# A change to a kernel

A Trainium2 kernel in Tile for eight cores. Each change is traced through the code before it is run; then its result is given, and at the end why.

## The inputs

From the reference program:

~~~python
kernel_name = 'mk_xattn_ffn_d1_seqx_r4_47affe'
~~~

The reference program's inputs, by name, type and shape, before any split over the cores:

~~~text
x: bfloat16 [16, 128, 512]
ctx_2048: bfloat16 [16, 128, 512]
L0_xattn_w: bfloat16 [512]
L0_xattn_u: bfloat16 [512]
L0_ffn_gate_w: bfloat16 [512, 16]
L0_ffn_gate_b: bfloat16 [16]
L0_ffn_ew1: bfloat16 [16, 512, 128]
L0_ffn_eb1: bfloat16 [16, 128]
L0_ffn_ew2: bfloat16 [16, 128, 512]
L0_ffn_eb2: bfloat16 [16, 512]
L0_ffn_sw1: bfloat16 [2, 512, 2048]
L0_ffn_sb1: bfloat16 [2, 2048]
L0_ffn_sw2: bfloat16 [2, 2048, 512]
L0_ffn_sb2: bfloat16 [2, 512]
~~~

## The kernel

This version passes the check below.

~~~python
import concourse.bass as bass
import concourse.tile as tile
from concourse import mybir
from concourse.masks import make_identity
from concourse.libnrt import (
    PhysicalAddress,
    get_dma_mask_from_physical,
    logical_to_physical_core_id,
)
FP = mybir.dt.float32
BF = mybir.dt.bfloat16
U32 = mybir.dt.uint32
ALU = mybir.AluOpType
AF = mybir.ActivationFunctionType
ET = mybir.EngineType
D = 512
E = 16
HS = 2048
T = 128
NB = 2
AHEAD = 2
EPS = 1e-5
def input_shard_spec():
    ax = ("core_a", "core_b", "hbm")
    return {"x": (ax, None, None), "ctx_2048": (ax, None, None)}
def kernel(tc: tile.TileContext, ins: dict, outs: list) -> None:
    nc = tc.nc
    out = outs[0][:]
    ins = {k: v[:] for k, v in ins.items()}
    groups = [list(range(8))]
    with (
        tc.sbuf_pool(name="const", bufs=1) as cp,
        tc.sbuf_pool(name="weights", bufs=1) as wp,
        tc.sbuf_pool(name="act", bufs=1) as ap,
        tc.sbuf_pool(name="hid", bufs=8) as hp,
        tc.psum_pool(name="tp", bufs=3) as tp,
        tc.psum_pool(name="hps", bufs=3) as hps,
        tc.psum_pool(name="accp", bufs=1) as accp,
    ):
        recv0 = cp.tile([128, 8, D], BF, name="recv0")
        recv1 = [cp.tile([128, 8, D // 2], BF, name=f"recv1{i}") for i in range(2)]
        with tc.collective(
            replica_groups=groups, shared_outs=[recv0[:], recv1[0][:], recv1[1][:]], sems=3
        ) as cc:
            body(tc, nc, ins, out, cp, wp, ap, hp, tp, hps, accp, recv0, recv1, cc)
def body(tc, nc, ins, out, cp, wp, ap, hp, tp, hps, accp, recv0, recv1, cc):
    V, A, G, S, P = nc.vector, nc.scalar, nc.gpsimd, nc.sync, nc.tensor
    TM = mybir.AxisListType.X
    def loads():
        t = {}
        t["x"] = [cp.tile([T, D], BF, name=f"x{b}") for b in range(NB)]
        t["c"] = [cp.tile([T, D], BF, name=f"c{b}") for b in range(NB)]
        S.dma_start(out=t["x"][0][:], in_=ins["x"][0])
        wu = cp.tile([128, 2, 4], BF, name="wu")
        A.dma_start(out=wu[:, 0, :], in_=ins["L0_xattn_w"].rearrange("(p c) -> p c", c=4))
        S.dma_start(out=t["x"][1][:], in_=ins["x"][1])
        S.dma_start(out=t["c"][0][:], in_=ins["ctx_2048"][0])
        A.dma_start(out=wu[:, 1, :], in_=ins["L0_xattn_u"].rearrange("(p c) -> p c", c=4))
        S.dma_start(out=t["c"][1][:], in_=ins["ctx_2048"][1])
        t["wu"] = wu
        bias_rows = cp.tile([48, 128], BF, name="bias_rows")
        gw = cp.tile([128, 4, E], BF, name="gw")
        b2 = cp.tile([128, D], BF, name="b2")
        G.memset(b2[:], 0.0)
        gb = cp.tile([1, E], BF, name="gb")
        t.update(bias_rows=bias_rows, gw=gw, b2=b2, gb=gb)
        w1 = [
            wp.tile([128, 4, 4, 128], BF, name=f"w1_{g}") for g in range(12)
        ]
        w2 = [wp.tile([128, 4, D], BF, name=f"w2_{g}") for g in range(12)]
        def load1(g):
            if g < 8:
                s, j = g // 4, g % 4
                S.dma_start(
                    out=w1[g][:].rearrange("p c j h -> p c (j h)"),
                    in_=ins["L0_ffn_sw1"][s, :, j * 512 : (j + 1) * 512].rearrange(
                        "(p c) h -> p c h", c=4
                    ),
                )
            else:
                e = (g - 8) * 4
                S.dma_start(
                    out=w1[g][:].rearrange("p e c h -> p e (c h)"),
                    in_=ins["L0_ffn_ew1"][e : e + 4].rearrange("e (p c) h -> p e (c h)", c=4),
                )
        def load2(g):
            if g < 8:
                s, j = g // 4, g % 4
                S.dma_start(
                    out=w2[g][:],
                    in_=ins["L0_ffn_sw2"][s, j * 512 : (j + 1) * 512, :].rearrange(
                        "(j p) d -> p j d", p=128
                    ),
                )
            else:
                e = (g - 8) * 4
                S.dma_start(
                    out=w2[g][:], in_=ins["L0_ffn_ew2"][e : e + 4].rearrange("e p d -> p e d")
                )
        for g in range(12):
            load1(g)
            if g == 0:
                S.dma_start(
                    out=gw[:], in_=ins["L0_ffn_gate_w"].rearrange("(p c) e -> p c e", c=4)
                )
                S.dma_start(out=gb[:], in_=ins["L0_ffn_gate_b"].unsqueeze(0))
                S.dma_start(out=b2[0:16, :], in_=ins["L0_ffn_eb2"])
                S.dma_start(out=b2[16:18, :], in_=ins["L0_ffn_sb2"])
            if g == 1:
                S.dma_start(
                    out=bias_rows[0:32, :],
                    in_=ins["L0_ffn_sb1"].rearrange("s (j p) -> (s j) p", p=128),
                )
                S.dma_start(out=bias_rows[32:48, :], in_=ins["L0_ffn_eb1"])
            if AHEAD <= g < 8:
                load2(g - AHEAD)
            elif g > 8:
                load2(g - AHEAD - 1)
        for g in range(12 - AHEAD - 1, 12):
            load2(g)
        t["w1"], t["w2"] = w1, w2
        return t
    def consts(t):
        k = {}
        idf = cp.tile([128, 128], FP, name="idf")
        make_identity(nc, idf[:])
        idb = cp.tile([128, 128], BF, name="idb")
        G.tensor_copy(out=idb[:], in_=idf[:])
        nhalf = cp.tile([128, 1], FP, name="nhalf")
        G.memset(nhalf[:], -0.5)
        eps = cp.tile([128, 1], FP, name="eps")
        G.memset(eps[:], EPS)
        nidf = cp.tile([128, 128], FP, name="nidf")
        G.tensor_scalar_mul(out=nidf[:], in0=idf[:], scalar1=-1.0)
        ones = cp.tile([128, T], FP, name="ones")
        V.memset(ones[:], 1.0)
        k.update(ones=ones, idf=idf, idb=idb, nhalf=nhalf, eps=eps, nidf=nidf)
        return k
    def consts1(t, k):
        wuf = cp.tile([128, 2, 4], FP, name="wuf")
        G.tensor_copy(out=wuf[:], in_=t["wu"][:])
        uw = cp.tile([128, 4], FP, name="uw")
        G.tensor_add(out=uw[:], in0=wuf[:, 0, :], in1=wuf[:, 1, :])
        nuw = cp.tile([128, 4], FP, name="nuw")
        G.tensor_scalar_mul(out=nuw[:], in0=uw[:], scalar1=-1.0)
        duw = cp.tile([128, 2, 128], FP, name="duw")
        for c in range(2):
            G.tensor_scalar_mul(out=duw[:, c, :], in0=k["idf"][:], scalar1=uw[:, 2 + c : 3 + c])
        oio = cp.tile([128, 130], FP, name="oio")
        G.memset(oio[:], 1.0)
        G.tensor_copy(out=oio[:, 1:129], in_=k["idf"][:])
        k.update(wuf=wuf, uw=uw, nuw=nuw, duw=duw, oio=oio)
    def consts2(k):
        ebase = cp.tile([128, E], FP, name="ebase")
        G.memset(ebase[:], 2.718281828459045)
        iot = cp.tile([128, E], FP, name="iot")
        G.iota(iot[:], pattern=[[1, E]], base=0, channel_multiplier=0,
               allow_small_or_imprecise_dtypes=True)
        ones1 = cp.tile([1, 128], BF, name="ones1")
        G.memset(ones1[:], 1.0)
        c18 = [cp.tile([128, T], BF, name=f"c18_{b}") for b in range(NB)]
        for b in range(NB):
            G.memset(c18[b][:], 0.0)
            G.memset(c18[b][0:32, :], 1.0)
        k.update(ebase=ebase, iot=iot, ones1=ones1, c18=c18)
    x1p, xT, xlo = [None] * NB, [None] * NB, [None] * NB
    class Wkv:
        def __init__(self, b):
            self.b = b
            n = f"_{b}"
            first = b == 0
            self.ob = ap.tile([128, 4, T + 1], FP, name="ob" + n)
            self.qp = [ap.tile([128, 2, 2 * T + 1], FP, name=f"qp{h}" + n) for h in range(2)]
            G.memset(self.ob[:, :, 0:1], 0.0 if first else -1e38)
            for h in range(2):
                G.memset(self.qp[h][:, :, 0:1], 0.0)
            self.rr = [ap.tile([128, 4, 2, T], FP, name=f"rr{h}" + n) for h in range(2)]
            if first:
                for h in range(2):
                    G.memset(self.rr[h][:, 0::2, :, 0:1], 0.0)
                    G.memset(self.rr[h][:, 1::2, :, 0:1], 1.0)
            self.gm = [
                ap.tile([128, 2, T], FP, name=f"gm{h}" + n) for h in range(1 if first else 2)
            ]
            self.ev = [ap.tile([128, 2, T], FP, name=f"ev{h}" + n) for h in range(2)]
            self.den = [ap.tile([128, 2, T], FP, name=f"den{h}" + n) for h in range(2)]
            self.num = [ap.tile([128, 2, T], FP, name=f"num{h}" + n) for h in range(2)]
            self.vT = ap.tile([128, 4, T], FP, name="vT" + n)
            self.kn = ap.tile([T, 4, 128], FP, name="kn" + n)
            self.mv = [ap.tile([128, 2], FP, name=f"mv{i}" + n) for i in range(2)]
            self.rs = [ap.tile([128, 1], FP, name=f"rs{i}" + n) for i in range(2)]
            self.st = ap.tile([128, 4, 6], FP, name="st" + n)
            self.x1 = cp.tile([T, 4, 128], FP, name="x1" + n)
            self.hi = cp.tile([128, 4, T], BF, name="xhi" + n)
            self.lo = cp.tile([128, 4, T], BF, name="xlo" + n)
            x1p[b], xT[b], xlo[b] = self.x1, self.hi, self.lo
            self.yps = []
        def rstd(self, i, act=False):
            if act:
                rs = self.rs[i][:]
                A.activation(out=rs, in_=self.mv[i][:, 1:2], func=AF.Ln, bias=K["eps"][:])
                A.activation(out=rs, in_=rs, func=AF.Exp, scale=-0.5)
                return
            V.tensor_scalar_add(out=self.mv[i][:, 1:2], in0=self.mv[i][:, 1:2], scalar1=EPS)
            G.tensor_tensor(out=self.rs[i][:], in0=self.mv[i][:, 1:2], in1=K["nhalf"][:], op=ALU.pow)
        def ln_stats(self):
            V.bn_stats(out=self.st[:, 0, :], in_=L["x"][self.b][:])
        def ln_aggr(self):
            V.bn_aggr(out=self.mv[0][:], in_=self.st[:, 0, :])
        def ln_bias(self):
            nm = self.xnm = ap.tile([T, 1], FP, name=f"xnm_{self.b}")
            G.tensor_scalar(
                out=nm[:], in0=self.mv[0][:, 0:1], scalar1=self.rs[0][:], scalar2=-1.0,
                op0=ALU.mult, op1=ALU.mult,
            )
        def ln_norm(self):
            xv = L["x"][self.b][:].rearrange("t (p c) -> t c p", c=4)
            for lo, hi in ((0, 1), (1, 2), (2, 4)):
                V.tensor_scalar(
                    out=self.kn[:, lo:hi], in0=xv[:, lo:hi],
                    scalar1=self.mv[0][:, 0:1], scalar2=self.rs[0][:],
                    op0=ALU.subtract, op1=ALU.mult,
                )
        def ln_norm_act(self, h):
            xv = L["x"][self.b][:].rearrange("t (p c) -> t c p", c=4)
            cs = slice(2 * h, 2 * h + 2)
            A.activation(
                out=self.kn[:, cs], in_=xv[:, cs], func=AF.Identity,
                bias=self.xnm[:], scale=self.rs[0][:],
            )
        def v_trans(self):
            vps = tp.tile([128, 4, T], BF, name="tp")
            cv = L["c"][self.b][:].rearrange("t (p c) -> t c p", c=4)
            for c in range(4):
                P.transpose(vps[:, c, :], cv[:, c, :], K["idb"][:])
            return vps
        def v_copy(self, vps):
            A.copy(out=self.vT[:], in_=vps[:])
        def k_trans(self):
            if self.b:
                kk = accp.tile([128, 4, T], FP, name="accB")
                self.k = [kk[:, c, :] for c in range(4)]
            else:
                k0 = hps.tile([128, T], FP, name="hps")
                k1 = hps.tile([128, T], FP, name="hps")
                k2 = tp.tile([128, 2, T], FP, name="tp")
                self.k = [k0[:], k1[:], k2[:, 0, :], k2[:, 1, :]]
                g0, g2 = self.gm[0], accp.tile([128, 2, T], FP, name="accB")
                self.g2 = g2
                self.g = [g0[:, 0, :], g0[:, 1, :], g2[:, 0, :], g2[:, 1, :]]
                for c in range(4):
                    P.transpose(self.k[c], self.kn[:, c, :], K["idf"][:])
                z = self.z = accp.tile([128, 2, T], FP, name="accA")
                self.g_start(2)
                for c in range(2):
                    P.matmul(
                        z[:, c, :], lhsT=self.kn[:, 2 + c, :], rhs=K["idf"][:],
                        start=(c == 0), stop=False,
                    )
                return
            for c in range(4):
                P.transpose(self.k[c], self.kn[:, c, :], K["idf"][:])
        def oscan(self, c):
            V.tensor_tensor_scan(
                out=self.ob[:, c, 1:], data0=self.k[c],
                data1=K["wuf"][:, 0, c : c + 1].to_broadcast([128, T]), initial=-1e38,
                op0=ALU.max, op1=ALU.add,
            )
        def gamma(self, c):
            V.tensor_sub(
                out=self.gm[c // 2][:, c % 2, :], in0=self.k[c], in1=self.ob[:, c, 0:T]
            )
        def relu_state(self, h):
            rr, gm = self.rr[h], self.gm[h]
            V.tensor_scalar(out=rr[:, 0], in0=gm[:], scalar1=0.0, scalar2=None, op0=ALU.max)
            V.tensor_scalar(out=rr[:, 1], in0=gm[:], scalar1=-1.0, scalar2=0.0, op0=ALU.mult, op1=ALU.max)
        def gamma_pe(self, c):
            P.matmul(
                self.g[c], lhsT=K["nidf"][:], rhs=self.ob[:, c, 0:T], start=False, stop=(c != 2)
            )
        def z_pe(self):
            for c in range(2):
                P.matmul(
                    self.z[:, c, :], lhsT=K["nidf"][:], rhs=self.ob[:, 2 + c, 0:T],
                    start=False, stop=(c == 1),
                )
        def z_uw(self):
            for c in range(2):
                P.matmul(
                    self.z[:, c, :], lhsT=K["duw"][:, c, :], rhs=K["ones"][:], start=False, stop=False
                )
        def exp_z(self):
            r = self.rr[1]
            A.activation(out=r[:, 3, :, 1:T], in_=self.z[:, :, 1:T], func=AF.Relu, scale=-1.0)
            A.activation(out=r[:, 2, :, 1:T], in_=self.z[:, :, 1:T], func=AF.Exp, scale=-1.0)
            A.activation(out=r[:, 3, :, 1:T], in_=r[:, 3, :, 1:T], func=AF.Exp, scale=-1.0)
        def g_start(self, c):
            P.matmul(
                self.g[c], lhsT=self.kn[:, c, :], rhs=K["idf"][:], start=(c != 3), stop=False
            )
        def exps(self, h, i, bias):
            sgn = -1.0 if i % 2 == 0 else 1.0
            for c in range(2):
                cc_ = 2 * h + c
                kw = {"bias": K["nuw" if i % 2 == 0 else "uw"][:, cc_ : cc_ + 1]} if bias else {}
                A.activation(
                    out=self.rr[h][:, i, c, 1:T], in_=self.g[cc_][:, 1:T], func=AF.Exp, scale=sgn, **kw
                )
        def exp_s(self, h):
            src = self.g2 if h else self.gm[0]
            for cs in ((slice(0, 2),) if h else (slice(0, 1), slice(1, 2))):
                for i, sgn in ((0, -1.0), (1, 1.0)):
                    A.activation(
                        out=self.rr[h][:, i, cs, 1:T], in_=src[:, cs, 1:T], func=AF.Exp, scale=sgn
                    )
        def cap(self, h, lo=0, hi=2):
            rr = self.rr[h]
            V.tensor_scalar_min(out=rr[:, lo:hi], in0=rr[:, lo:hi], scalar1=1.0)
        def capped(self, h, i, out, in1, op):
            V.scalar_tensor_tensor(
                out=out, in0=self.f(self.rr[h][:, i]), scalar=1.0, in1=in1, op0=ALU.min, op1=op
            )
        def relu_c(self):
            for c in range(2):
                G.tensor_scalar(
                    out=self.rr[0][:, 3, c, 1:T], in0=self.gm[0][:, c, 1:T],
                    scalar1=K["uw"][:, c : c + 1], scalar2=0.0, op0=ALU.add, op1=ALU.min,
                )
        def exp_c(self):
            r3 = self.rr[0][:, 3]
            A.activation(out=r3[:, :, 1:T], in_=r3[:, :, 1:T], func=AF.Exp)
        def ap0(self, h):
            self.capped(h, 2, self.f(self.ev[h][:]), self.qp[h][:, 1, 0 : 2 * T], ALU.mult)
        def cap_c(self, h, c):
            rr = self.rr[h]
            V.tensor_scalar_min(out=rr[:, 0:2, c], in0=rr[:, 0:2, c], scalar1=1.0)
        def scan_c(self, h, c):
            rr = self.rr[h]
            V.tensor_tensor_scan(
                out=self.qp[h][:, 0, 1 + c * T : 1 + c * T + T], data0=rr[:, 0, c], data1=rr[:, 1, c],
                initial=0.0, op0=ALU.mult, op1=ALU.add,
            )
        def aq_c(self, h, c):
            V.scalar_tensor_tensor(
                out=self.den[h][:, c], in0=self.rr[h][:, 2, c], scalar=1.0,
                in1=self.qp[h][:, 0, c * T : c * T + T], op0=ALU.min, op1=ALU.mult,
            )
        def ap_c(self, h, c):
            V.scalar_tensor_tensor(
                out=self.ev[h][:, c], in0=self.rr[h][:, 2, c], scalar=1.0,
                in1=self.qp[h][:, 1, c * T : c * T + T], op0=ALU.min, op1=ALU.mult,
            )
        def den_pe(self, h):
            d = hps.tile([128, 2 * T], FP, name="hps")
            P.matmul(d[:], lhsT=K["idf"][:], rhs=self.f(self.rr[h][:, 3]), start=True, stop=False)
            P.matmul(d[:], lhsT=K["idf"][:], rhs=self.f(self.den[h][:]), start=False, stop=True)
            r = self.f(self.den[h][:])
            A.activation(out=r, in_=d[:], func=AF.Ln)
            A.activation(out=r, in_=r, func=AF.Exp, scale=-1.0)
        def aq0(self, h):
            self.capped(h, 2, self.f(self.den[h][:]), self.qp[h][:, 0, 0 : 2 * T], ALU.mult)
        def den0(self, h):
            d = self.den[h]
            V.tensor_add(out=d[:], in0=d[:], in1=self.rr[h][:, 3])
        def wv0(self, h):
            G.tensor_mul(out=self.num[h][:], in0=self.rr[h][:, 3], in1=self.vT[:, 2 * h : 2 * h + 2])
        def wvr0(self, h):
            for c in range(2):
                G.tensor_mul(
                    out=self.num[h][:, c], in0=self.num[h][:, c], in1=self.den[h][:, c]
                )
        def ar0(self, h):
            r2 = self.f(self.rr[h][:, 2])
            self.capped(h, 2, r2, self.f(self.den[h][:]), ALU.mult)
        def arp0(self, h, cs):
            qv = self.qp[h][:, 1, 0 : 2 * T].rearrange("p (c t) -> p c t", c=2)
            V.tensor_mul(out=self.ev[h][:, cs], in0=self.rr[h][:, 2, cs], in1=qv[:, cs])
        def exp_state(self, h):
            A.activation(out=self.rr[h][:, 0:2], in_=self.rr[h][:, 0:2], func=AF.Exp, scale=-1.0)
        def relu_bonus(self, h, c):
            rr, gm = self.rr[h], self.gm[h]
            cc_ = 2 * h + c
            V.tensor_scalar(
                out=rr[:, 2, c, :], in0=gm[:, c, :], scalar1=K["uw"][:, cc_ : cc_ + 1],
                scalar2=0.0, op0=ALU.add, op1=ALU.max,
            )
            V.scalar_tensor_tensor(
                out=rr[:, 3, c, :], in0=rr[:, 2, c, :], scalar=K["uw"][:, cc_ : cc_ + 1],
                in1=gm[:, c, :], op0=ALU.subtract, op1=ALU.subtract,
            )
        def relu_pool(self, h):
            for c in range(2):
                cc_ = 2 * h + c
                G.tensor_scalar(
                    out=self.rr[h][:, 2, c, :], in0=self.gm[h][:, c, :],
                    scalar1=K["uw"][:, cc_ : cc_ + 1], scalar2=0.0, op0=ALU.add, op1=ALU.max,
                )
        def relu_act(self, h, which=(2, 3)):
            rr, gm = self.rr[h], self.gm[h]
            for i, sgn, bias in ((2, 1.0, "uw"), (3, -1.0, "nuw")):
                if i not in which:
                    continue
                for c in range(2):
                    cc_ = 2 * h + c
                    A.activation(
                        out=rr[:, i, c, :], in_=gm[:, c, :], func=AF.Relu, scale=sgn,
                        bias=K[bias][:, cc_ : cc_ + 1],
                    )
        def exp_bonus(self, h):
            rr = self.rr[h]
            A.activation(out=rr[:, 2:4], in_=rr[:, 2:4], func=AF.Exp, scale=-1.0)
        def pool_ev(self, h):
            G.tensor_mul(out=self.ev[h][:], in0=self.rr[h][:, 1], in1=self.vT[:, 2 * h : 2 * h + 2])
        def pool_wv(self, h):
            G.tensor_mul(out=self.num[h][:], in0=self.rr[h][:, 3], in1=self.vT[:, 2 * h : 2 * h + 2])
        def f(self, t):
            return t.rearrange("p c t -> p (c t)")
        def scan(self, h, i):
            rr = self.rr[h]
            d1 = rr[:, 1] if i == 0 else self.ev[h][:]
            V.tensor_tensor_scan(
                out=self.qp[h][:, i, 1:], data0=self.f(rr[:, 0]), data1=self.f(d1), initial=0.0,
                op0=ALU.mult, op1=ALU.add,
            )
        def aq(self, h):
            V.tensor_mul(
                out=self.f(self.den[h][:]), in0=self.f(self.rr[h][:, 2]), in1=self.qp[h][:, 0, 0 : 2 * T]
            )
        def den_(self, h, eng):
            rr = self.rr[h]
            d = self.den[h]
            eng.tensor_add(out=d[:], in0=d[:], in1=rr[:, 3])
        def recip(self, h, act):
            d = self.den[h]
            if act:
                A.activation(out=d[:], in_=d[:], func=AF.Ln)
                A.activation(out=d[:], in_=d[:], func=AF.Exp, scale=-1.0)
            else:
                V.reciprocal(out=d[:], in_=d[:])
        def ap(self, h):
            V.tensor_mul(
                out=self.f(self.ev[h][:]), in0=self.f(self.rr[h][:, 2]), in1=self.qp[h][:, 1, 0 : 2 * T]
            )
        def num_(self, h):
            self.ap(h)
            self.wvadd(h)
        def wvadd(self, h, cs=slice(0, 2), eng=V):
            eng.tensor_add(out=self.num[h][:, cs], in0=self.num[h][:, cs], in1=self.ev[h][:, cs])
        def y_pool(self, h):
            G.tensor_mul(out=self.num[h][:], in0=self.num[h][:], in1=self.den[h][:])
        def y_(self, h, cs=(0, 1)):
            for c in cs:
                V.tensor_mul(out=self.num[h][:, c], in0=self.num[h][:, c], in1=self.den[h][:, c])
        def x_add(self, h):
            y = tp.tile([T, 258], FP, name="tp")
            if not h:
                self.yt2 = []
            self.yt2.append(y)
            self.yps.append(y[:].rearrange("t (c p) -> t c p", c=2)[:, :, 0:128])
            xv = L["x"][self.b][:].rearrange("t (p c) -> t c p", c=4)
            P.matmul(y[:], lhsT=wz[:, 0:128], rhs=wz[:], start=True, stop=False)
            P.matmul(self.yps[h], lhsT=K["idb"][:], rhs=xv[:, 2 * h : 2 * h + 2], start=False, stop=False)
        def y_add(self, h, c, src, stop):
            oc, ic = (128, 0) if c else (0, 1)
            P.matmul(
                self.yt2[h][:, oc : oc + 129], lhsT=src[h][:, c, :], rhs=K["oio"][:, ic : ic + 129],
                start=False, stop=stop,
            )
        def stats2(self, h):
            for c in range(2):
                V.bn_stats(out=self.st[:, 2 * h + c, :], in_=self.yps[h][:, c, :])
        def y_x1(self, h, parts=(0, 1)):
            if 0 in parts:
                self.yt = tp.tile([T, 2, 128], FP, name="tp")
                for c in range(2):
                    P.transpose(self.yt[:, c, :], self.num[h][:, c, :], K["idf"][:])
            if 1 not in parts:
                return
            y = self.yt
            cs = slice(2 * h, 2 * h + 2)
            V.tensor_add(
                out=self.x1[:, cs], in0=y[:], in1=L["x"][self.b][:].rearrange("t (p c) -> t c p", c=4)[:, cs]
            )
            V.bn_stats(out=self.st[:, h, :], in_=self.x1[:, cs].rearrange("t c p -> t (c p)"))
            self.yps.append(self.x1[:, cs])
        def x1_copy(self, h):
            A.copy(out=self.x1[:, 2 * h : 2 * h + 2], in_=self.yps[h][:])
        def ln2(self, n, act=False):
            V.bn_aggr(out=self.mv[1][:], in_=self.st[:, 0:n].rearrange("t s x -> t (s x)"))
            self.rstd(1, act)
        def ln2_norm(self):
            mean, rs = self.mv[1][:, 0:1], self.rs[1][:]
            for h in range(2):
                V.tensor_scalar(
                    out=self.kn[:, 2 * h : 2 * h + 2], in0=self.yps[h][:],
                    scalar1=mean, scalar2=rs, op0=ALU.subtract, op1=ALU.mult,
                )
        def mean_first(self):
            self.mx = ap.tile([T, 1], FP, name="mx")
            self.nmx = ap.tile([T, 1], FP, name="nmx")
            V.tensor_scalar(
                out=self.mx[:], in0=self.yt2[0][:, 128:129], scalar1=1.0 / D,
                scalar2=self.mv[0][:, 0:1], op0=ALU.mult, op1=ALU.add,
            )
            G.tensor_scalar_mul(out=self.nmx[:], in0=self.mx[:], scalar1=-1.0)
        def center_first(self):
            n = f"_{self.b}"
            s23 = self.yt2[1][:, 128:129]
            mean = ap.tile([T, 1], FP, name="mean" + n)
            nm = ap.tile([T, 1], FP, name="nm" + n)
            self.xc = ap.tile([128, 4, T], BF, name="xc" + n)
            V.tensor_scalar(
                out=mean[:], in0=s23, scalar1=1.0 / D, scalar2=self.mx[:], op0=ALU.mult, op1=ALU.add
            )
            A.activation(out=nm[:], in_=s23, func=AF.Identity, scale=-1.0 / D, bias=self.nmx[:])
            for c in range(2):
                V.tensor_scalar(
                    out=self.kn[:, c], in0=self.yps[0][:, c, :], scalar1=mean[:], scalar2=None,
                    op0=ALU.subtract,
                )
            A.activation(out=self.kn[:, 2:4], in_=self.yps[1][:], func=AF.Identity, bias=nm[:])
            n0 = hps.tile([128, T], FP, name="hps")
            n1 = accp.tile([128, T], FP, name="accA")
            n2 = tp.tile([128, 2, T], FP, name="tp")
            self.nps = [n0[:], n1[:], n2[:, 0, :], n2[:, 1, :]]
            self.n2 = n2
            for c in range(4):
                P.transpose(self.nps[c], self.kn[:, c, :], K["idf"][:])
        def center_copy(self, c):
            V.tensor_copy(out=self.xc[:, c], in_=self.nps[c])
        def rstd_first(self):
            n = f"_{self.b}"
            var, rs = self.mv[1][:, 1:2], self.rs[1][:]
            rsb = ap.tile([T, 128], FP, name="rsb" + n)
            self.rsp = ap.tile([128, T], FP, name="rsp" + n)
            self.xn = ap.tile([128, 4, T], FP, name="xn" + n)
            self.rsb = rsb
            V.bn_aggr(out=self.mv[1][:], in_=self.st[:].rearrange("t s x -> t (s x)"))
            A.activation(out=rs, in_=var, func=AF.Ln, bias=K["eps"][:])
            A.activation(out=rsb[:], in_=rs.to_broadcast([T, 128]), func=AF.Exp, scale=-0.5)
        def rsp_first(self):
            rp = hps.tile([128, T], FP, name="hps")
            rsb = self.rsb
            P.transpose(rp[:], rsb[:], K["idf"][:])
            A.copy(out=self.rsp[:], in_=rp[:])
        def scale(self, out, c):
            V.tensor_mul(out=out[:, c], in0=self.nps[c], in1=self.rsp[:])
        def scale_first(self):
            for c in range(4):
                self.scale(self.hi, c)
        def low_first(self):
            V.tensor_mul(
                out=self.xn[:, 2:4], in0=self.n2[:],
                in1=self.rsp[:].unsqueeze(1).to_broadcast([128, 2, T]),
            )
            for h in range(2):
                cs = slice(2 * h, 2 * h + 2)
                G.tensor_sub(out=self.lo[:, cs], in0=self.xn[:, cs], in1=self.hi[:, cs])
        def n_trans(self):
            self.nps = []
            for h in range(2):
                n = tp.tile([128, 2, T], FP, name="tp")
                self.nps.append((2 * h, 2 * h + 2, n[:]))
                for c in range(2):
                    P.transpose(n[:, c, :], self.kn[:, 2 * h + c, :], K["idf"][:])
                V.tensor_copy(out=self.hi[:, 2 * h : 2 * h + 2], in_=n[:])
        def low(self):
            for lo, hi, n in self.nps:
                src = self.hi[:, lo] if hi - lo == 1 else self.hi[:, lo:hi]
                dst = self.lo[:, lo] if hi - lo == 1 else self.lo[:, lo:hi]
                V.tensor_sub(out=dst, in0=n, in1=src)
    cbc = [None] * NB
    acc = {}
    def warm_t(src, n):
        ps = hps.tile([128, 128], FP, name="hps")
        for _ in range(n):
            P.transpose(ps[:], src, K["idf"][:])
    def warm(n):
        ps = hps.tile([128, 4, T], FP, name="hps")
        for _ in range(n):
            P.matmul(ps[:].rearrange("p c t -> p (c t)"), lhsT=K["idb"][:], rhs=L["x"][0][:], start=True, stop=True)
    class Router:
        def __init__(self, b):
            self.b = b
        def logits(self):
            b = self.b
            gw, gb = L["gw"], L["gb"]
            lg = tp.tile([T, E], FP, name="tp")
            for i, src in enumerate((xT[b], xlo[b])):
                for c in range(4):
                    P.matmul(lg[:], lhsT=src[:, c, :], rhs=gw[:, c, :], start=(i == 0 and c == 0), stop=False)
            P.matmul(lg[:], lhsT=K["ones1"][:], rhs=gb[:], start=False, stop=True)
            self.lg = lg
        def top(self, act):
            n = f"_{self.b}"
            l = ap.tile([T, E], FP, name="l" + n)
            V.tensor_copy(out=l[:], in_=self.lg[:])
            yield
            m8 = ap.tile([T, 8], FP, name="m8" + n)
            V.max(out=m8[:], in_=l[:])
            yield
            l0 = ap.tile([T, E], FP, name="l0" + n)
            V.tensor_scalar(out=l0[:], in0=l[:], scalar1=m8[:, 0:1], scalar2=None, op0=ALU.subtract)
            ex = ap.tile([T, E], FP, name="ex" + n)
            self.l0, self.ex = l0, ex
            if not act:
                G.tensor_tensor(out=ex[:], in0=K["ebase"][:], in1=l0[:], op=ALU.pow)
            i8 = ap.tile([T, 8], U32, name="i8" + n)
            V.max_index(out=i8[:], in_max=m8[:], in_values=l[:])
            yield
            i2 = ap.tile([T, 2], FP, name="i2" + n)
            V.tensor_copy(out=i2[:], in_=i8[:, 0:2])
            yield
            mk = ap.tile([T, 2, E], FP, name="mk" + n)
            iot = K["iot"]
            V.tensor_scalar(out=mk[:, 0], in0=iot[:], scalar1=i2[:, 0:1], scalar2=None, op0=ALU.is_equal)
            V.tensor_scalar(out=mk[:, 1], in0=iot[:], scalar1=i2[:, 1:2], scalar2=None, op0=ALU.is_equal)
            yield
            V.tensor_add(out=mk[:, 0], in0=mk[:, 0], in1=mk[:, 1])
            self.mk = mk
        def gate(self):
            n = f"_{self.b}"
            ex = self.ex
            sm = ap.tile([T, 1], FP, name="sm" + n)
            V.reduce_sum(out=sm[:], in_=ex[:], axis=TM)
            yield
            V.reciprocal(out=sm[:], in_=sm[:])
            yield
            cw = ap.tile([T, E], FP, name="cw" + n)
            V.scalar_tensor_tensor(
                out=cw[:], in0=ex[:], scalar=sm[:], in1=self.mk[:, 0], op0=ALU.mult, op1=ALU.mult
            )
            self.cw = cw
        def spread(self):
            cps = tp.tile([E, T], FP, name="tp")
            P.transpose(cps[:], self.cw[:], K["idf"][:])
            V.tensor_copy(out=K["c18"][self.b][0:16, :], in_=cps[:])
        def bcast(self):
            b = self.b
            c18 = K["c18"][b]
            scr = nc.dram_tensor(f"cscr{b}", [E, T], BF)
            G.dma_start(out=scr[:, :], in_=c18[0:16, :])
            bc = cp.tile([128, E, T], BF, name=f"cbc{b}")
            G.dma_start(
                out=bc[:].rearrange("p e t -> p (e t)"),
                in_=scr[:, :].rearrange("e t -> (e t)").partition_broadcast(128),
            )
            cbc[b] = bc
    hs = {}
    def mm1(b, g, between=None):
        raw = b == 0 and g < 2
        if b == 0 and g in (1, 2, 8):
            ps = tp.tile([128, 4, T], FP, name="tp")
        else:
            ps = hps.tile([128, 4, T], FP, name="hps")
        w1 = L["w1"]
        order = [(j, c) for j in range(4) for c in range(4)]
        first = b == 0 and g < 3
        x = m0.xc if raw else xT[b]
        if first:
            order.sort(key=lambda jc: jc[1])
        for n, (j, c) in enumerate(order):
            if n == 6 and between:
                between()
            lhs = w1[g][:, c, j, :] if g < 8 else w1[g][:, j, c, :]
            P.matmul(
                ps[:, j, :], lhsT=lhs, rhs=x[:, c, :],
                start=(n == 0 if first else c == 0), stop=(n == 15 if first else c == 3),
            )
        hs[b, g] = [ps, None]
    def act(b, g):
        ps, _ = hs[b, g]
        h = hp.tile([128, 4, T], BF, name="h")
        if b == 0 and g < 2:
            hf = ap.tile([128, 4, T], FP, name=f"hf{g}")
            for j in range(4):
                V.tensor_mul(out=hf[:, j, :], in0=ps[:, j, :], in1=m0.rsp[:])
                if (g, j) == (0, 0):
                    m0.scale(m0.xn, 0)
            ps = hf
        for j in range(4):
            A.activation(
                out=h[:, j, :], in_=ps[:, j, :], func=AF.Gelu, bias=K["b1"][:, g * 4 + j : g * 4 + j + 1]
            )
        hs[b, g][1] = h
    def comb(g):
        if g >= 8:
            e = (g - 8) * 4
            h = hs[1, g][1]
            V.tensor_mul(out=h[:], in0=h[:], in1=cbc[1][:, e : e + 4, :])
    started = set()
    def mm2(b, g):
        for i in range(b + 1):
            mm2h(b, g, i)
    def mm2h(b, g, i):
        h = hs[b, g][1]
        n = D // (b + 1)
        cs = slice(i * n, i * n + n)
        if (b, i) not in acc:
            acc[b, i] = accp.tile([T, n], FP, name="accB" if b and not i else "accA")
        last = 11 if b else 7
        if g == last - 1:
            P.matmul(acc[b, i][:], lhsT=K["c18"][b][:], rhs=L["b2"][:, cs], start=False, stop=False)
        for j in range(4):
            P.matmul(
                acc[b, i][:], lhsT=h[:, j, :], rhs=L["w2"][g][:, j, cs],
                start=((b, i) not in started), stop=(g == last and j == 3),
            )
            started.add((b, i))
    res = [cp.tile([T, D], FP, name=f"res{i}") for i in range(2)]
    def shared0():
        V.tensor_add(
            out=res[0][:].rearrange("t (p c) -> t p c", c=4),
            in0=acc[0, 0][:].rearrange("t (p c) -> t p c", c=4),
            in1=x1p[0][:].rearrange("t c p -> t p c"),
        )
    def experts0(g, extra):
        h = hs[0, g][1]
        for j in range(4):
            e = (g - 8) * 4 + j
            o = tp.tile([T, D], FP, name="tp")
            P.matmul(o[:], lhsT=h[:, j, :], rhs=L["w2"][g][:, j, :], start=True, stop=True)
            r = res[(e + 1) % 2]
            if e == 0:
                V.tensor_scalar_mul(out=r[:], in0=o[:], scalar1=r0.cw[:, e : e + 1])
            else:
                V.scalar_tensor_tensor(
                    out=r[:], in0=o[:], scalar=r0.cw[:, e : e + 1], in1=r[:], op0=ALU.mult, op1=ALU.add
                )
            next(extra, None)
        if g == 11:
            V.tensor_add(out=recv0[:, 0, :], in0=res[0][:], in1=res[1][:])
    def finish(b, i, recv, sem):
        n = D // (b + 1)
        lo, hi = i * n, i * n + n
        o = recv[:, 0, :]
        if b:
            V.tensor_add(
                out=o.rearrange("t (p c) -> t p c", c=4),
                in0=acc[b, i][:].rearrange("t (p c) -> t p c", c=4),
                in1=x1p[b][:, :, lo // 4 : hi // 4].rearrange("t c p -> t p c"),
            )
        for arm in tc.SwitchCoreId([ET.Pool, ET.SP], n=512):
            me = int(arm) % 128
            rank = arm.logical % 8
            if rank:
                dst = logical_to_physical_core_id(
                    arm.logical - rank, arm.node_id_4, trn_type="TRN2"
                )
                pa = PhysicalAddress.from_phys(dst, node_id=arm.node_id_4)
                cc.remote_dma(
                    recv[:, rank, :], o, remote_sem=sem,
                    pid=pa.pnc, routing_id=pa.rid,
                    dma_engine_mask=get_dma_mask_from_physical(me, dst),
                )
            else:
                inc = sum(
                    bin(get_dma_mask_from_physical(
                        logical_to_physical_core_id(arm.logical + r, arm.node_id_4, trn_type="TRN2"), me
                    )).count("1")
                    for r in range(1, 8)
                )
                cc.wait_entry_barrier(synchronizes=[recv[:]])
                cc.wait_inc(sem, inc, acquire=[recv[:]])
                ov = out.rearrange("(r b) t d -> b t r d", b=NB)
                S.dma_start(out=ov[b, :, :, lo:hi], in_=recv[:])
    r0, r1 = Router(0), Router(1)
    LAG = 4
    if True:
        def chain1():
            m1.gamma(1)
            m0.low_first()
            m1.oscan(2)
            m1.relu_state(0)
            m1.oscan(3)
            m1.relu_bonus(0, 0)
            m1.gamma(2)
            m1.gamma(3)
            m1.relu_bonus(0, 1)
            m1.relu_state(1)
            yield
            yield
            yield
            r0.logits()
            top = r0.top(True)
            next(top)
            m1.relu_bonus(1, 0)
            next(top)
            m1.relu_bonus(1, 1)
            next(top)
            A.preload_act_table_set("natural_log_exp_and_others")
            m1.exp_state(0)
            m1.exp_bonus(0)
            A.activation(out=r0.ex[:], in_=r0.l0[:], func=AF.Exp)
            m1.exp_state(1)
            m1.exp_bonus(1)
            for h in range(2):
                m1.pool_ev(h)
                m1.pool_wv(h)
            m1.scan(0, 0)
            m1.aq(0)
            gate = r0.gate()
            m1.den_(0, V)
            m1.recip(0, True)
            A.preload_act_table_set("gelu_and_others")
            next(gate)
            next(top)
            next(gate)
            for _ in top:
                pass
            m1.scan(1, 0)
            next(gate, None)
            m1.aq(1)
            m1.scan(0, 1)
            m1.den_(1, V)
            m1.ap(0)
            m1.scan(1, 1)
            m1.wvadd(0)
            m1.ap(1)
            m1.y_(0)
            m1.wvadd(1)
            m1.recip(1, False)
            yield
            yield
            yield
            r0.spread()
            m1.y_(1)
            yield
            m1.y_x1(0)
            yield
            m1.y_x1(1)
            m1.ln2(2)
            m1.ln2_norm()
            yield
            m1.n_trans()
            m1.low()
            yield
        def router1():
            r1.logits()
            yield from r1.top(False)
            yield
            yield
            yield from r1.gate()
            yield
            r1.spread()
            r1.bcast()
            yield
        ch = chain1()
        rt = router1()
        def second(b, g):
            if b:
                comb(g)
                mm2(b, g)
            elif g < 8:
                mm2(b, g)
            else:
                experts0(g, rt)
                if g == 11:
                    finish(0, 0, recv0, cc.sems[0])
        seq = [(0, g) for g in range(12)] + [(1, g) for g in range(12)]
        def step(i):
            if i:
                mm1(*seq[i])
                act(*seq[i])
    with tc.manual_schedule():
        L = loads()
        A.preload_act_table_set("natural_log_exp_and_others")
        wz = cp.tile([128, 258], BF, name="wz")
        V.memset(wz[:], 0.0)
        wps = hps.tile([128, 128], FP, name="hps")
        def warm0(n):
            for _ in range(n):
                P.matmul(wps[:], lhsT=wz[:, 0:128], rhs=wz[:, 0:128], start=True, stop=True)
        K = consts(L)
        warm0(31)
        m0 = Wkv(0)
        m1 = Wkv(1)
        m0.ln_stats()
        m0.ln_aggr()
        m0.rstd(0, True)
        m1.ln_stats()
        consts1(L, K)
        m0.ln_norm()
        vps = m0.v_trans()
        m0.v_copy(vps)
        m0.k_trans()
        m1.ln_aggr()
        m1.rstd(0, True)
        m1.ln_bias()
        m0.oscan(0)
        m0.oscan(1)
        m0.gamma(0)
        m0.gamma(1)
        m0.g_start(3)
        m0.z_uw()
        m0.oscan(2)
        m0.gamma_pe(2)
        m0.oscan(3)
        m0.gamma_pe(3)
        m0.z_pe()
        m0.exp_s(0)
        m0.relu_c()
        m0.cap_c(0, 0)
        m0.cap_c(0, 1)
        m0.exps(0, 2, True)
        m0.exp_s(1)
        m0.exp_c()
        m0.exp_z()
        m0.pool_ev(0)
        vps = m1.v_trans()
        m1.v_copy(vps)
        m0.scan_c(0, 0)
        m0.scan_c(0, 1)
        m0.aq_c(0, 0)
        m0.cap(1)
        m0.aq_c(0, 1)
        m0.wv0(0)
        warm_t(K["idf"][:], 5)
        m0.den_pe(0)
        m1.ln_norm_act(0)
        m0.pool_ev(1)
        m0.scan_c(1, 0)
        m0.scan_c(1, 1)
        m0.wv0(1)
        m0.aq_c(1, 0)
        m0.aq_c(1, 1)
        m0.x_add(0)
        m0.x_add(1)
        m0.den_pe(1)
        m0.wvr0(0)
        m0.scan(0, 1)
        m0.scan(1, 1)
        m0.ar0(0)
        m0.ap0(1)
        m0.arp0(0, slice(0, 2))
        m0.wvadd(1, slice(0, 1))
        m0.wvadd(1, slice(1, 2), G)
        m0.y_(1, (1, 0))
        bps = hps.tile([128, 48], BF, name="hps")
        P.transpose(bps[:], L["bias_rows"][:], K["idb"][0:48, 0:48])
        b1 = cp.tile([128, 48], FP, name="b1")
        A.copy(out=b1[:], in_=bps[:])
        K["b1"] = b1
        m1.ln_norm_act(1)
        for src in (m0.num, m0.ev):
            for c in range(2):
                m0.y_add(0, c, src, c == 1 and src is m0.ev)
        m0.y_add(1, 1, m0.num, False)
        m0.y_add(1, 0, m0.num, True)
        m0.mean_first()
        m0.stats2(0)
        m1.k_trans()
        m0.center_first()
        m0.center_copy(0)
        m0.center_copy(1)
        for c in range(2, 4):
            A.copy(out=m0.xc[:, c], in_=m0.nps[c])
        m0.x1_copy(0)
        m0.stats2(1)
        m0.rstd_first()
        m0.x1_copy(1)
        consts2(K)
        mm1(0, 0)
        mm1(0, 1, m0.rsp_first)
        A.preload_act_table_set("gelu_and_others")
        m1.oscan(0)
        m1.oscan(1)
        m1.gamma(0)
        m0.scale_first()
        act(0, 0)
        act(0, 1)
        m0.scale(m0.xn, 1)
        for i in range(2, 5):
            step(i)
        for i in range(1, 8):
            if i > 5:
                step(i)
            elif i == 5:
                act(0, 5)
            if i >= LAG:
                second(*seq[i - LAG])
            if i == 4:
                mm1(0, 5)
            next(ch, None)
        second(0, 4)
        step(8)
        second(0, 5)
        next(ch, None)
        step(9)
        next(ch, None)
        second(0, 6)
        step(10)
        second(0, 7)
        next(ch, None)
        shared0()
        step(11)
    with tc.manual_schedule(engines={ET.Activation, ET.SP, ET.DVE, ET.Pool}):
        for i in range(12, 24):
            step(i)
            if i - LAG < 20:
                second(*seq[i - LAG])
        for g in range(8, 12):
            comb(g)
        for h in range(2):
            for g in range(8, 12):
                mm2h(1, g, h)
            finish(1, h, recv1[h], cc.sems[1 + h])
~~~

## The check

Each version is built for the chip and then run in the instruction-level simulator with its race detector on. The run must end, and the outputs must be finite and agree with the reference within bounds. A version can fail by a data race, a semaphore race, a deadlock, NaN or inf, wrong values, a read of memory that it has not written, or a refusal by the build. The simulator fills memory that was never written with NaN and refuses most reads of bytes that still belong to an earlier tile. Tile gives a tile its slot at its first write; tiles of one tag take their slots in the order in which the code first writes them, while other ready work may be reordered; a deadlock over slots is found when the kernel is built. The race detector takes semaphore waits and drains, with what follows from them, as order. Queue order serves between TensorE's matmuls and transposes, except in the row-tile case below; on another engine it does not order a compute instruction's write after an earlier compute instruction's read, whatever the distance. It also counts as data races, when nothing orders them, two engines on one PSUM bank and 32-partition quadrant, reads included; two matmuls from different row tiles of one tiling mode into one bank and quadrant; and two Pool instructions in which different Q7 cores both read or both write the same 16 partitions, the cores being counted from each operand's start partition. A wait on an engine's compute instruction covers its earlier compute instructions. Most reads of SBUF or PSUM bytes last written under another tensor's name are refused, padding included.

## Change 1, to the kernel above

~~~diff
--- before.py
+++ after.py
@@ -981,23 +981,26 @@
                 second(*seq[i - LAG])
             if i == 4:
                 mm1(0, 5)
-            next(ch, None)
+            if i < 7:
+                next(ch, None)
         second(0, 4)
+        next(ch, None)
         step(8)
         second(0, 5)
-        next(ch, None)
         step(9)
         next(ch, None)
         second(0, 6)
         step(10)
+        next(ch, None)
         second(0, 7)
-        next(ch, None)
         shared0()
         step(11)
+        second(0, 8)
+        next(ch, None)
     with tc.manual_schedule(engines={ET.Activation, ET.SP, ET.DVE, ET.Pool}):
         for i in range(12, 24):
             step(i)
-            if i - LAG < 20:
+            if 12 < i < 20 + LAG:
                 second(*seq[i - LAG])
         for g in range(8, 12):
             comb(g)
~~~

### Trace

1. Hunks in order.
 - Loop `for i in range(1, 8)`: `next(ch, None)` becomes conditional on `i < 7`, so the loop makes six calls instead of seven.
 - After `second(0, 4)` a `next(ch, None)` is added. The call after `second(0, 5)` goes, the one after `step(9)` stays, one is added after `step(10)`, and the one after `second(0, 7)` goes.
 - After `step(11)` come `second(0, 8)` and a last `next(ch, None)`.
 - In the second schedule block, the guard `i - LAG < 20` becomes `12 < i < 20 + LAG`.
 - Touched: the order of `chain1` segments, pool tags `tp`, `accA` and `c18`, the m1 tiles `hi` and `lo`, and generator `rt`.

2. Count of chain steps. `chain1` has ten yields. Segment 1 runs `m1.gamma(1)` to `relu_state(1)`; 2 and 3 are empty. Segment 4 runs `r0.logits()` to `m1.recip(1, False)`; 5 and 6 are empty. Segment 7 is `r0.spread(); m1.y_(1)`, 8 is `m1.y_x1(0)`, 9 is `m1.y_x1(1); m1.ln2(2); m1.ln2_norm()`, and 10 is `m1.n_trans(); m1.low()`. Old calls: seven in the loop plus three. New calls: six in the loop, then after `second(0,4)`, `step(9)`, `step(10)` and `second(0,8)`, again ten. No segment is lost.

3. Does `second` lose or repeat a group? Old: i=12 gave `seq[8]` = (0,8), and i=23 gave `seq[19]` = (1,7). New: i=12 is skipped, i=13 gives (0,9), i=23 gives (1,7), and (0,8) is issued earlier. Each group runs once.

4. Is `c18[0]` ready for the bias matmul? `if g == last - 1` with `last = 7` reads `K["c18"][0]` at g=6. `r0.spread()` now runs in segment 7, right after `second(0, 4)` and before `second(0, 6)`. The write `V.tensor_copy(out=K["c18"][self.b][0:16, :], in_=cps[:])` still precedes in code order. This closes.

5. Are the operands of `second(0, 8)` itself ready? It calls `experts0(8, rt)`. `hs[0, 8][1]` comes from `act(0,8)` in `step(8)`. `r0.cw` was written in segment 4, at i=4. `res` is first written at e=0 and e=1 by `V.tensor_scalar_mul` for e=0 (r = res[1]), while for e=1 r = res[0], accumulated into. `res[0]` was written by `shared0()`, which is ahead of `step(11)`. These close.

6. What else does `experts0` drive? Its loop ends each trip with `next(extra, None)`, and `extra` is `rt`. No other line advances `rt`, so the first call falls at g=8, j=0. That starts `router1`, whose first line is `r1.logits()`.
 - In it, `for i, src in enumerate((xT[b], xlo[b]))` issues `P.matmul(lg[:], lhsT=src[:, c, :], ...)` with b=1, so it reads `xT[1]` (m1.hi, tile `xhi_1`) and `xlo[1]` (`xlo_1`).

7. Who writes those bytes before that read? `m1.hi` is allocated in `Wkv.__init__` with no memset. Its only write is `V.tensor_copy(out=self.hi[:, 2 * h : 2 * h + 2], in_=n[:])` in `n_trans`, because `scale_first` is called on m0 only. `m1.lo` is written only in `low`. Both belong to segment 10.
 - Old order: segment 10 came after `second(0, 7)`, well before i=12. New order: segment 10 is the `next(ch, None)` after `second(0, 8)`.
 - So the four trips of the g=8 loop trace, in order: expert 0 with all of `r1.logits()` and the copy to `l`; expert 1 with `V.max`; expert 2 with the subtraction, the pow and `max_index`; expert 3 with the copy to `i2`. Only then is `n_trans` traced.

8. Could dependency tracking or reordering rescue the read? A read traced before the write is at most a write-after-read pair, so the later write is held behind the read. TensorE is also outside any freedom here: in the first block `tc.manual_schedule()` covers all engines in the printed order, and the transposes of `n_trans` come after the logits matmuls on the TensorE queue. Nothing supplies the data sooner. `xhi_1` has its own name in the `bufs=1` pool `const`, and it has no earlier write and hence no slot content of its own.

9. Remaining places. In the moved segments 8 and 9, `y_x1` takes `tp` tiles that `V.tensor_add` drains at once; `ln2_norm` reads SBUF slices `self.x1[:, cs]`, so no `tp` slot stays held. `step(12)` reads `xT[1]` after segment 10, which is in order. No second fault shows.

10. Weighing. The logits read of m1's normalized activations precedes their first write on every schedule, since the trace order itself has it first. The expected failure is a read of memory never written. Should the simulator let the bytes through, NaN would follow in the logits; a refusal at build over a tile without a slot is the other variant. The unwritten read is met first.

Verdict before the run: it reads memory that it has not written, or goes out of bounds (chance of passing: 3 in 100).

### Result

The version read memory that it had not written, or went out of bounds.

~~~text
concourse.bass_interp.WorkerFailure: Worker process crashed during simulation: 1 (exit code 1), 2 (exit code 1), 3 (exit code 1), 4 (exit code 1), 5 (exit code 1), 6 (exit code 1), 7 (exit code 1), 8 (exit code 1)
Worker 1 raised RuntimeError: Attempt to read data for sbuf tensor xhi_1_298 (id: 94) accessed memory that's uninitialized
(The other workers' errors are in this exception's `raised`, and on stderr.)
~~~

## Trying a fix

Steps 6 and 7 found it: the sbuf tensor xhi_1_298 (id: 94) is `m1.hi`, read by `r1.logits()` inside `second(0, 8)` before segment 10 writes it. Putting the last `next(ch, None)` ahead supplies both `hi` and `lo`, and keeps `second(0, 8)` in the first block.

~~~diff
--- before.py
+++ after.py
@@ -996,6 +996,6 @@
         shared0()
         step(11)
+        next(ch, None)
         second(0, 8)
-        next(ch, None)
     with tc.manual_schedule(engines={ET.Activation, ET.SP, ET.DVE, ET.Pool}):
         for i in range(12, 24):
~~~

The tenth chain call now traces `n_trans` and `low` before `router1` starts, so `xhi_1` and `xlo_1` are both written. The two `tp` tiles of `n_trans` are drained by `low` before the expert outputs and `lg` take the three slots. Four `h` tiles are live there, of eight. The generator still gets its sixteen calls. What remains is a hidden ordering or slot fault in the moved segments, which looks unlikely. Chance of passing: 91 in 100.

The patched version passed the check.

The run confirms that pulling the tenth chain segment before `second(0, 8)` removes the refused read; the patched version was not run on a chip. It cures the fault, since `n_trans` and `low` now write both tiles before `router1` starts. What it gives up is issuing the g=8 experts ahead of that segment. They stay in the first block, and the other moved pulls and the new guard stand.

## Why change 1 failed

The rule that decides is that a tile must be written before it is read; it comes from the stated check. Before the change these lines were protected because the tenth pull followed `second(0, 7)`, while g=8, which first advances `rt`, ran only at i=12. A chip (not run) would be harmed: the code would route the second batch on bytes that this kernel had not yet written.

The trace in hindsight. Right outcome by the right cause; steps 6 and 7 decided it. Step 5 is false where it says "`res` is first written at e=0 and e=1": only `res[1]` is first written there, at e=0, and `res[0]` is first written by `shared0()`, as its own last lines say. Step 1 lists `c18` as a pool tag, but the tiles are named `c18_0` and `c18_1`, and neither the moved segments nor `second(0, 8)` takes an `accA` tile; the finding does not use this. Step 8's claim that the first `tc.manual_schedule()` "covers all engines" rests on a default not printed, but the finding does not need it. The result settles step 10's variants: the simulator refused the read, with neither NaN nor a build refusal. The patched version passed with one pair of lines exchanged.

To carry over. When a call that advances a Python generator is moved ahead of a pull on another generator, list what each `next` traces and check that each tile it reads is written earlier in the traced order, by plain code or by a segment already pulled; when pulls are added, moved or cut, recount them against the yields.
